# A change to a kernel

A Trainium2 kernel in raw Bass for eight cores. Each change is traced through the code before it is run; then its result is given, and at the end why.

## The inputs

From the reference program:

~~~python
kernel_name = 'mk_sandwich_d1_jaxref_2048_1ad3da'
def setup_inputs(seed: int = 0):
    np.random.seed(seed)
    _w = jnp.asarray
    def _L0_attn_setup():
        import jax, jax.numpy as jnp
        import numpy as np
        HIDDEN_DIM = 2048
        NUM_HEADS = 16
        HEAD_DIM = HIDDEN_DIM // NUM_HEADS
        key = jax.random.key(seed)
        ks = jax.random.split(key, 5)
        B, S, D = (1, 2048, HIDDEN_DIM)
        scale = 1.0 / np.sqrt(D)
        return {'x': jax.random.normal(ks[0], (B, S, D), dtype=jnp.float32), 'w_q': jax.random.normal(ks[1], (D, D), dtype=jnp.float32) * scale, 'w_k': jax.random.normal(ks[2], (D, D), dtype=jnp.float32) * scale, 'w_v': jax.random.normal(ks[3], (D, D), dtype=jnp.float32) * scale, 'w_o': jax.random.normal(ks[4], (D, D), dtype=jnp.float32) * scale}
    _L0_attn_in = _L0_attn_setup()
    def _L0_ffn_setup():
        import jax, jax.numpy as jnp
        import numpy as np
        DIM_IN = 2048
        DIM_HIDDEN = 8192
        key = jax.random.key(seed)
        k_x, k_g, k_u, k_d = jax.random.split(key, 4)
        s_in = 1.0 / np.sqrt(DIM_IN)
        s_hid = 1.0 / np.sqrt(DIM_HIDDEN)
        x = jax.random.normal(k_x, (4, 2048, DIM_IN), dtype=jnp.float32)
        w_gate = jax.random.uniform(k_g, (DIM_HIDDEN, DIM_IN), jnp.float32, -s_in, s_in)
        w_up = jax.random.uniform(k_u, (DIM_HIDDEN, DIM_IN), jnp.float32, -s_in, s_in)
        w_down = jax.random.uniform(k_d, (DIM_IN, DIM_HIDDEN), jnp.float32, -s_hid, s_hid)
        return {'x': x, 'w_gate': w_gate, 'w_up': w_up, 'w_down': w_down}
    _L0_ffn_in = _L0_ffn_setup()
    _d = {
        "L0_attn_x": _L0_attn_in["x"],
        "L0_attn_w_q": _L0_attn_in["w_q"],
        "L0_attn_w_k": _L0_attn_in["w_k"],
        "L0_attn_w_v": _L0_attn_in["w_v"],
        "L0_attn_w_o": _L0_attn_in["w_o"],
        "L0_ffn_w_gate": _L0_ffn_in["w_gate"],
        "L0_ffn_w_up": _L0_ffn_in["w_up"],
        "L0_ffn_w_down": _L0_ffn_in["w_down"],
    }
    _x0 = _d["L0_attn_x"]
    _d["L0_attn_x"] = jax.random.normal(jax.random.fold_in(jax.random.key(seed), 1), (4, 2048, 2048), dtype=_x0.dtype)
    del _x0
    return _d
~~~

## The kernel

This version passes the check below.

~~~python
import contextlib
import numpy as np
import concourse.bass as bass
import concourse.mybir as mybir
from concourse.bass_utils import run_bass_kernel_spmd
F32 = mybir.dt.float32
BF16 = mybir.dt.bfloat16
U8 = mybir.dt.uint8
AF = mybir.ActivationFunctionType
ALU = mybir.AluOpType
D = 2048
S = 2048
NQ = 1024
H = 16
NKC = 16
NTC = 16
NQC = 8
NHC = 64
EPS = 1e-5
QK = float(np.float32(1.0) / np.float32(np.sqrt(128.0)))
SH = 3.0
LN1T_O = 0
VT_O = 65536
OT_O = 131072
W_O = 163840
R_O = W_O + 12288
C_O = R_O + 34816
class Ctr:
    __slots__ = ("s", "n")
    def __init__(self, s):
        self.s = s
        self.n = 0
class Buf:
    __slots__ = ("h", "wid")
    def __init__(self, h, wid):
        self.h = h
        self.wid = wid
    def __call__(self, off, *dims):
        return bass.AP(self.h, off, [[self.wid, 128]] + [list(d) for d in dims])
    def r(self, off, n):
        return bass.AP(self.h, off, [[self.wid, 128], [1, n]])
def build_nc():
    nc = bass.Bass("TRN2", target_bir_lowering=False)
    xb = nc.dram_tensor("xb", [S, D], F32, kind="ExternalInput").ap()
    wq = nc.dram_tensor("wq", [H, 128, D], F32, kind="ExternalInput").ap()
    wk = nc.dram_tensor("wk", [H, 128, D], F32, kind="ExternalInput").ap()
    wv = nc.dram_tensor("wv", [4, 4, 128, D], F32, kind="ExternalInput").ap()
    wo = nc.dram_tensor("wo", [NKC, 128, D], F32, kind="ExternalInput").ap()
    wg = nc.dram_tensor("wg", [NHC, 128, D], F32, kind="ExternalInput").ap()
    wu = nc.dram_tensor("wu", [NHC, 128, D], F32, kind="ExternalInput").ap()
    wd = nc.dram_tensor("wd", [4, 16, 128, D], F32, kind="ExternalInput").ap()
    idn = nc.dram_tensor("idn", [128, 128], F32, kind="ExternalInput").ap()
    x2s = nc.dram_tensor("x2s", [NQ, D], F32).ap()
    out = nc.dram_tensor("out", [NQ, D], F32, kind="ExternalOutput").ap()
    es = contextlib.ExitStack()
    def at(name, off, wid, dt):
        with contextlib.ExitStack() as st:
            if off:
                st.enter_context(nc.sbuf_tensor("pad_" + name, [128, off], U8))
            h = st.enter_context(nc.sbuf_tensor(name, [128, wid], dt))
        return Buf(h, wid)
    PS = Buf(es.enter_context(nc.psum_tensor("ps", [128, 4096], F32)), 4096)
    LN1T = at("ln1t", LN1T_O, 32768, BF16)
    VT = at("vt", VT_O, 32768, BF16)
    OT = at("ot", OT_O, 16384, BF16)
    XS = at("xs", OT_O, 6144, F32)
    XN = at("xn", OT_O + 24576, 4096, BF16)
    W = at("w", W_O, 6144, BF16)
    WV = at("wvs", R_O, 16384, BF16)
    KT = at("kt", R_O, 4096, BF16)
    QT = at("qt", R_O + 8192, 2048, BF16)
    PT = at("pt", R_O + 12288, 5120, BF16)
    TA = at("ta", R_O + 22528, 1024, BF16)
    TB = at("tb", R_O + 24576, 1024, BF16)
    RB = at("rb", R_O + 26624, 1024, BF16)
    REC = at("rec", R_O + 28672, 512, F32)
    PVC = at("pvc", R_O + 30720, 1024, F32)
    TC0 = at("tc0", OT_O + 30720, 1024, BF16)
    IDENT = at("ident", C_O, 128, BF16)
    ONES = at("ones", C_O + 256, 128, BF16)
    ST = at("st", C_O + 512, 48, F32)
    MV = at("mv", C_O + 704, 8, F32)
    SDV = at("sdv", C_O + 736, 8, F32)
    FS = at("fs", C_O + 768, 192, F32)
    KON = at("kon", C_O + 1536, 2, F32)
    WO = [at("wo0", VT_O, 8192, BF16), at("wo1", VT_O + 16384, 8192, BF16),
          at("wo2", VT_O + 32768, 8192, BF16)]
    WOL = [at("wo12", W_O + 8192, 2048, BF16), at("wo13", W_O, 2048, BF16),
           at("wo14", LN1T_O + 12288, 2048, BF16), at("wo15", W_O + 4096, 2048, BF16)]
    XR = at("xr", LN1T_O + 16384, 6144, F32)
    XN3 = at("xn3", LN1T_O + 40960, 6144, BF16)
    TT = at("tt", LN1T_O + 53248, 2048, F32)
    LN3T = at("ln3t", R_O, 16384, BF16)
    WE = [at("we%d" % i, W_O + 4096 * i, 2048, BF16) for i in range(3)]
    WE += [at("we%d" % (3 + i), OT_O + 4096 * i, 2048, BF16) for i in range(3)]
    WX = [at("wx%d" % i, LN1T_O + 4096 * i, 2048, BF16) for i in range(3)]
    SIL = at("sil", OT_O + 12288, 2048, F32)
    RING = at("ring", OT_O, 16384, BF16)
    GA = at("ga", VT_O, 32768, BF16)
    GB = at("gb", LN1T_O, 32768, BF16)
    FO = at("fo", R_O, 12288, BF16)
    X2 = [at("x2_0", R_O + 24576, 2048, F32), at("x2_1", W_O, 2048, F32)]
    X2 += [at("x2_%d" % (2 + i), VT_O + 8192 * i, 2048, F32) for i in range(6)]
    def G(hc, off, n):
        return GA.r(1024 * hc + off, n) if hc < 32 else GB.r(1024 * (hc - 32) + off, n)
    def C(name):
        return Ctr(es.enter_context(nc.semaphore(name)))
    ops = {"t": [], "v": [], "s": [], "g": [], "y": []}
    past = {}
    def op(e, f, ctr=None, k=1):
        if ctr is None:
            ops[e].append(f)
            return None
        ctr.n += k
        ops[e].append(lambda eng, f=f, s=ctr.s, k=k: f(eng).then_inc(s, k))
        return ctr, ctr.n
    def wt(e, *toks):
        for tok in toks:
            if tok is None:
                continue
            c, v = tok
            if past.get((e, c), 0) >= v:
                continue
            past[(e, c)] = v
            ops[e].append(lambda eng, s=c.s, v=v: eng.wait_ge(s, v))
    def dma(e, dst, src, ctr):
        return op(e, lambda eng: eng.dma_start(dst, src), ctr, 16)
    def mm(dst, lhsT, rhs, start, stop, ctr=None):
        return op("t", lambda e: e.matmul(dst, lhsT, rhs, start=start, stop=stop), ctr)
    def act(dst, src, fn, ctr, bias=0.0, scale=1.0):
        return op("s", lambda e: e.activation(dst, src, fn, bias=bias, scale=scale), ctr)
    def copy_s(dst, src, ctr):
        return op("s", lambda e: e.activation(dst, src, AF.Copy), ctr)
    def tadd(dst, a, b, ctr):
        def f(e):
            with nc.allow_low_precision("bf16 softmax denominator tree"):
                return e.tensor_tensor(dst, a, b, ALU.add)
        return op("v", f, ctr)
    dI = C("dI")
    vK = C("vK")
    k_ident = dma("g", IDENT.r(0, 128), idn[:, :], dI)
    op("v", lambda e: e.memset(ONES.r(0, 128), 1.0))
    op("v", lambda e: e.memset(KON.r(0, 1), EPS))
    k_const = op("v", lambda e: e.memset(KON.r(1, 1), -SH), vK)
    wt("s", k_const)
    EPSC = KON.r(0, 1)
    NEGSH = KON.r(1, 1)
    dX = [C("dX%d" % i) for i in range(3)]
    dWV = [[C("dWV%d%d" % (i, c)) for c in range(4)] for i in range(2)]
    dW = [C("dW%d" % i) for i in range(3)]
    vB = C("vB")
    vM = C("vM")
    sSD = C("sSD")
    vRS = C("vRS")
    vXN = C("vXN")
    tT = C("tT")
    sT = C("sT")
    tV = C("tV")
    sV = C("sV")
    tG = C("tG")
    x_in, aggr, xnorm, xt_pe, lnt = {}, {}, {}, {}, {}
    bank_free = {b: None for b in range(8)}
    def x_load(tc):
        if tc >= 3:
            wt("y", xnorm[tc - 3])
        x_in[tc] = dma("y", XS.r((tc % 3) * 2048, 2048), xb[tc * 128:(tc + 1) * 128, :], dX[tc % 3])
    def row_aggr(p):
        wt("v", (vB, vB.n))
        return op("v", lambda e: e.bn_aggr(MV.r(p * 2, 2), ST.r(p * 24, 24)), vM)
    def row_rstd(p, tok):
        wt("s", tok)
        sd = act(SDV.r(p * 2, 1), MV.r(p * 2 + 1, 1), AF.Sqrt, sSD, bias=EPSC)
        wt("v", sd)
        rs = op("v", lambda e: e.reciprocal(SDV.r(p * 2 + 1, 1), SDV.r(p * 2, 1)), vRS)
        wt("v", rs)
        return rs
    def x_stats(tc):
        p, sl = tc % 2, tc % 3
        wt("v", x_in[tc], aggr.get(tc - 2))
        for c in range(4):
            op("v", lambda e, c=c: e.bn_stats(ST.r(p * 24 + c * 6, 6), XS.r(sl * 2048 + c * 512, 512)), vB)
        aggr[tc] = row_aggr(p)
    def x_norm(tc):
        p, sl = tc % 2, tc % 3
        row_rstd(p, aggr[tc])
        if tc >= 2:
            wt("v", xt_pe[tc - 2])
        xnorm[tc] = op("v", lambda e: e.tensor_scalar(
            XN.r(p * 2048, 2048), XS.r(sl * 2048, 2048), MV.r(p * 2, 1), SDV.r(p * 2 + 1, 1),
            ALU.subtract, ALU.mult), vXN)
    def x_transpose(tc):
        if tc == 0:
            wt("t", k_ident)
        wt("t", xnorm[tc])
        for q in range(4):
            wt("t", bank_free[q])
            for i in range(4):
                kc = 4 * q + i
                tok = mm(PS.r(q * 512 + i * 128, 128), XN.r((tc % 2) * 2048 + kc * 128, 128),
                         IDENT.r(0, 128), True, True, tT if i == 3 else None)
            wt("s", tok)
            bank_free[q] = copy_s(LN1T(4 * q * 2048 + tc * 128, (2048, 4), (1, 128)),
                                  PS(q * 512, (128, 4), (1, 128)), sT)
        xt_pe[tc] = tok
        lnt[tc] = bank_free[3]
    wv_in = {}
    def wv_load(g):
        for c in range(4):
            if g >= 2:
                wt("g", v_pe[(NTC - 1, g - 2)])
            wv_in[(g, c)] = dma("g", WV.r((g % 2) * 8192 + c * 2048, 2048), wv[g, c, :, :], dWV[g % 2][c])
    v_pe = {}
    v_sb = {}
    v_n = [0]
    def v_proj(tc, g):
        b = 4 + v_n[0] % 4
        v_n[0] += 1
        wt("t", lnt[tc], bank_free[b])
        for kc in range(NKC):
            if kc % 4 == 0:
                wt("t", wv_in[(g, kc // 4)])
            tok = mm(PS.r(b * 512, 512), LN1T.r(kc * 2048 + tc * 128, 128),
                     WV.r((g % 2) * 8192 + kc * 512, 512), kc == 0, kc == NKC - 1,
                     tV if kc == NKC - 1 else None)
        v_pe[(tc, g)] = tok
        wt("s", tok)
        bank_free[b] = v_sb[g] = copy_s(VT.r(g * 8192 + tc * 512, 512), PS.r(b * 512, 512), sV)
    w_in = {}
    w_done = {}
    def w_load(m):
        wt("g", w_done.get(m - 3))
        src = wq if m % 2 == 0 else wk
        w_in[m] = dma("g", W.r((m % 3) * 2048, 2048), src[m // 2, :, :], dW[m % 3])
    for tc in range(3):
        x_load(tc)
    wv_load(0)
    wv_load(1)
    for m in range(3):
        w_load(m)
    x_stats(0)
    x_stats(1)
    x_norm(0)
    x_transpose(0)
    x_load(3)
    x_stats(2)
    x_norm(1)
    for k in range(NTC):
        if k + 4 < NTC:
            x_load(k + 4)
        if k + 3 < NTC:
            x_stats(k + 3)
        if k + 2 < NTC:
            x_norm_later = k + 2
        else:
            x_norm_later = None
        if k == 0:
            x_transpose(1)
        if x_norm_later is not None:
            x_norm(x_norm_later)
        v_proj(k, 0)
        if k + 2 < NTC:
            x_transpose(k + 2)
        if k >= 4:
            v_proj(k - 4, 1)
    wv_load(2)
    for tc in range(12, NTC):
        v_proj(tc, 1)
    wv_load(3)
    for g in (2, 3):
        for tc in range(NTC):
            v_proj(tc, g)
    sG = C("sG")
    tS = C("tS")
    sE = C("sE")
    tPV = C("tPV")
    sPV = C("sPV")
    vT = C("vT")
    vR = C("vR")
    tD = C("tD")
    vRec = C("vRec")
    vO = C("vO")
    tO = C("tO")
    dWO = [C("dWO%d" % i) for i in range(7)]
    k_sb, q_sb = {}, {}
    rot = [0]
    def next_bank():
        rot[0] += 1
        return 6 + (rot[0] - 1) % 2
    def proj_group(h, gi):
        b = next_bank()
        m = 2 * h if gi < 2 else 2 * h + 1
        t0 = 512 * gi if gi < 2 else 512 * (gi - 2)
        for kc in range(NKC):
            if kc == 0:
                wt("t", bank_free[b], w_in[m])
            last = kc == NKC - 1
            tok = mm(PS.r(b * 512, 512), W.r((m % 3) * 2048 + kc * 128, 128),
                     LN1T.r(kc * 2048 + t0, 512), kc == 0, last, tG if last else None)
            if last:
                w_done[m] = tok
                wt("s", tok)
                if gi < 2:
                    dst = QT.r((h % 2) * 1024 + t0, 512)
                else:
                    dst = KT.r((h % 2) * 2048 + t0, 512)
                bank_free[b] = copy_s(dst, PS.r(b * 512, 512), sG)
                if gi < 2:
                    q_sb[(h, gi)] = bank_free[b]
                else:
                    k_sb[(h, gi - 2)] = bank_free[b]
            yield
    exp_tok, pv_tok, tree_tok, sum_tok, pvc_tok, o_tok = {}, {}, {}, {}, {}, {}
    def scores(h, i):
        pr = i % 2
        if i == 0:
            wt("t", q_sb[(h, 0)], q_sb[(h, 1)])
            wt("t", bank_free[0], bank_free[1])
        if i == 1:
            wt("t", bank_free[2], bank_free[3])
        if i % 4 == 0:
            wt("t", k_sb[(h, i // 4)])
        n = 16 * h + i
        if n >= 2:
            wt("t", exp_tok[n - 2])
        for hf in range(2):
            tok = mm(PS.r(pr * 1024 + hf * 512, 512), KT.r((h % 2) * 2048 + i * 128, 128),
                     QT.r((h % 2) * 1024 + hf * 512, 512), True, True, tS if hf else None)
        wt("s", tok)
        if n >= 5:
            wt("s", pv_tok[n - 5], tree_tok[(n - 5) // 2])
        exp_tok[n] = act(PT.r((n % 5) * 1024, 1024), PS.r(pr * 1024, 1024), AF.Exp, sE,
                         bias=NEGSH, scale=QK)
        bank_free[2 * pr] = bank_free[2 * pr + 1] = exp_tok[n]
    def pv(h, i):
        n = 16 * h + i
        if i == 0:
            wt("t", v_sb[h // 4], bank_free[4], bank_free[5])
        wt("t", exp_tok[n])
        for hf in range(2):
            tok = mm(PS.r((4 + hf) * 512, 512), VT.r((h // 4) * 8192 + i * 512 + (h % 4) * 128, 128),
                     PT.r((n % 5) * 1024 + hf * 512, 512), i == 0, i == 15, tPV if hf else None)
        pv_tok[n] = tok
        if i == 15:
            wt("s", tok)
            if h >= 1:
                wt("s", o_tok[(h - 1, 1)])
            pvc_tok[h] = copy_s(PVC.r(0, 1024), PS.r(2048, 1024), sPV)
            bank_free[4] = bank_free[5] = pvc_tok[h]
    def tree(h, i):
        n = 16 * h + i
        r = i // 4
        dst = TA if i % 4 == 1 else TB
        wt("v", exp_tok[n], (vT, vT.n), (vR, vR.n))
        tree_tok[n // 2] = tadd(dst.r(0, 1024), PT.r(((n - 1) % 5) * 1024, 1024),
                                PT.r((n % 5) * 1024, 1024), vT)
        if i % 4 != 3:
            return
        wt("v", tree_tok[n // 2])
        part = tadd((TC0 if r == 0 else TA).r(0, 1024), TA.r(0, 1024), TB.r(0, 1024), vT)
        if r == 0:
            return
        wt("v", part)
        if r == 1 and h >= 1:
            wt("v", den_tok[(h - 1, 1)])
        sum_tok[h] = tadd(RB.r(0, 1024), (TC0 if r == 1 else RB).r(0, 1024), TA.r(0, 1024), vR)
    den_tok = {}
    def denominators(h, hf, b):
        wt("t", sum_tok[h], bank_free[b])
        den_tok[(h, hf)] = tok = mm(PS.r(b * 512, 512), ONES.r(0, 128), RB.r(hf * 512, 512), True, True, tD)
        wt("v", tok, (vO, vO.n))
        bank_free[b] = rec = op("v", lambda e: e.reciprocal(REC.r(0, 512), PS.r(b * 512, 512)), vRec)
        wt("v", rec, pvc_tok[h])
        o_tok[(h, hf)] = op("v", lambda e: e.tensor_tensor(
            OT.r(h * 1024 + hf * 512, 512), PVC.r(hf * 512, 512), REC.r(0, 512), ALU.mult), vO)
    wo_in = {}
    def wo_load(c, tok):
        wt("g", tok)
        wo_in[c] = dma("g", WO[c](0, (2048, 4), (1, 2048)),
                       bass.AP(wo.tensor, c * 4 * 128 * D, [[D, 128], [128 * D, 4], [1, D]]), dWO[c])
    def wo_last(kc, tok):
        wt("g", tok)
        wo_in[kc] = dma("g", WOL[kc - 12].r(0, 2048), wo[kc, :, :], dWO[kc - 9])
    def wo_at(kc, j):
        return WO[kc // 4].r((kc % 4) * 2048 + j * 512, 512) if kc < 12 else WOL[kc - 12].r(j * 512, 512)
    o_pe = {}
    def o_bank(n):
        if n in (6, 7):
            return n - 6
        return [6, 7, 2, 3, 4, 5][(n if n < 6 else n - 8) % 6]
    def oproj(n, kc):
        qc, j = n // 4, n % 4
        b = o_bank(n)
        if kc == 0:
            wt("t", bank_free[b])
        wt("t", wo_in[kc // 4 if kc < 12 else kc], o_tok[(kc, 0 if qc < 4 else 1)])
        tok = mm(PS.r(b * 512, 512), OT.r(kc * 1024 + qc * 128, 128),
                 wo_at(kc, j), kc == 0, kc == NKC - 1,
                 tO if kc == NKC - 1 else None)
        if kc == NKC - 1:
            o_pe[n] = tok
    for gi in range(4):
        for _ in proj_group(0, gi):
            pass
    w_load(3)
    def fill_of(h):
        for hh, gi in ((h, 4), (h, 5), (h + 1, 0), (h + 1, 1), (h + 1, 2), (h + 1, 3)):
            if hh == H:
                break
            yield from proj_group(hh, gi)
            if gi == 5 and h + 2 < H:
                w_load(2 * h + 4)
            if gi == 1 and h + 2 < H:
                w_load(2 * h + 5)
            if gi == 5 and h == H - 2:
                wo_last(12, w_done[2 * h + 1])
            if gi == 1 and h == H - 2:
                wo_last(13, w_done[2 * h + 2])
            if gi == 5 and h == H - 1:
                wo_last(14, w_done[2 * h + 1])
                wo_last(15, w_done[2 * h + 1])
        if h == H - 1:
            for n in (0, 1):
                for kc in range(14):
                    oproj(n, kc)
                    yield
    FILL = [6, 6, 6, 6, 6, 6, 6, 6, 6, 6, 6, 6, 6, 6, 6, 6]
    LASTFILL = [4, 4, 4, 4, 4, 4, 4, 4, 3, 4, 3, 4, 3, 4, 3, 4]
    for h in range(H):
        fills = FILL if h < H - 1 else LASTFILL
        fill = fill_of(h)
        for i in range(16):
            scores(h, i)
            if h >= 1 and i in (3, 6):
                denominators(h - 1, 0 if i == 3 else 1, next_bank())
            for _ in range(fills[i]):
                next(fill, None)
            if i >= 2:
                pv(h, i - 2)
            elif h >= 1:
                pv(h - 1, 14 + i)
            if i % 2:
                tree(h, i)
            if i == 1 and h in (4, 8, 12):
                wo_load(h // 4 - 1, pv_tok[16 * h - 1])
        next(fill, None)
    oproj(0, 14)
    pv(H - 1, 14)
    oproj(1, 14)
    pv(H - 1, 15)
    for n in (2, 3):
        for kc in range(15):
            oproj(n, kc)
        denominators(H - 1, n - 2, n - 2)
    for kc in range(15):
        oproj(4, kc)
    dXR = [C("dXR%d" % i) for i in range(3)]
    dXS = [C("dXS%d" % i) for i in range(3)]
    vP = C("vP")
    sTT = C("sTT")
    vAd = C("vAd")
    vN3 = C("vN3")
    tT3 = C("tT3")
    sT3 = C("sT3")
    dWE = [C("dWE%d" % i) for i in range(9)]
    xr_in, x2_st, n3_tok, t3_pe, add_tok = {}, {}, {}, {}, {}
    ln3 = {}
    def xr_load(qc):
        sl = qc % 3
        if qc >= 3:
            wt("y", x2_st[qc - 3], n3_tok[qc - 3])
        else:
            wt("y", w_done[2 * H - 1])
        xr_in[qc] = dma("y", XR.r(sl * 2048, 2048), xb[qc * 128:(qc + 1) * 128, :], dXR[sl])
    def o_stats(n):
        b = o_bank(n)
        wt("v", o_pe[n])
        op("v", lambda e: e.bn_stats(ST.r((n % 4) * 6, 6), PS.r(b * 512, 512)), vB)
    def o_chain(qc):
        sl, p = qc % 3, qc % 2
        rs = row_rstd(0, row_aggr(0))
        nm = op("v", lambda e: e.tensor_scalar(MV.r(4, 1), MV.r(0, 1), SDV.r(1, 1), -1.0, ALU.mult, ALU.mult), vP)
        wt("s", nm)
        tt = []
        for j in range(4):
            n = 4 * qc + j
            wt("s", add_tok.get((qc - 1, j)))
            b = o_bank(n)
            tt.append(act(TT.r(j * 512, 512), PS.r(b * 512, 512), AF.Identity, sTT,
                          bias=MV.r(4, 1), scale=SDV.r(1, 1)))
            bank_free[b] = tt[-1]
        wt("v", xr_in[qc])
        def add(j):
            wt("v", tt[j])
            o = sl * 2048 + j * 512
            add_tok[(qc, j)] = op("v", lambda e: e.tensor_tensor(
                XR.r(o, 512), XR.r(o, 512), TT.r(j * 512, 512), ALU.add), vAd)
        def stats(j):
            wt("v", add_tok[(qc, j)])
            op("v", lambda e: e.bn_stats(ST.r(24 + j * 6, 6), XR.r(sl * 2048 + j * 512, 512)), vB)
        add(0)
        add(1)
        stats(0)
        add(2)
        stats(1)
        add(3)
        stats(2)
        stats(3)
        wt("y", add_tok[(qc, 3)])
        x2_st[qc] = dma("y", x2s[qc * 128:(qc + 1) * 128, :], XR.r(sl * 2048, 2048), dXS[sl])
    def o_norm(qc):
        sl = qc % 3
        row_rstd(1, row_aggr(1))
        if qc >= 3:
            wt("v", t3_pe[qc - 3])
        n3_tok[qc] = op("v", lambda e: e.tensor_scalar(
            XN3.r(sl * 2048, 2048), XR.r(sl * 2048, 2048), MV.r(2, 1), SDV.r(3, 1),
            ALU.subtract, ALU.mult), vN3)
        if qc + 3 < NQC:
            xr_load(qc + 3)
    def t3(qc, q):
        b = q % 2
        wt("t", n3_tok[qc], bank_free[b])
        for i in range(4):
            kc = 4 * q + i
            tok = mm(PS.r(b * 512 + i * 128, 128), XN3.r((qc % 3) * 2048 + kc * 128, 128),
                     IDENT.r(0, 128), True, True, tT3 if i == 3 else None)
        t3_pe[qc] = tok
        wt("s", tok)
        bank_free[b] = copy_s(LN3T(4 * q * 1024 + qc * 128, (1024, 4), (1, 128)),
                              PS(b * 512, (128, 4), (1, 128)), sT3)
        ln3[qc] = bank_free[b]
    we_in, we_done = {}, {}
    def we_buf(m):
        return WX[m] if m < 3 else WE[m % 6]
    def we_load(m, tok=None):
        wt("g", tok, we_done.get(m - 6) if m >= 9 else None)
        src = wg if m % 2 == 0 else wu
        we_in[m] = dma("g", we_buf(m).r(0, 2048), src[m // 2, :, :], dWE[m if m < 3 else 3 + m % 6])
    for qc in range(3):
        xr_load(qc)
    for m in range(3):
        we_load(m, w_done[2 * H - 1])
    for n in range(5):
        oproj(n, 15)
        o_stats(n)
        if n == 3:
            o_chain(0)
    t3_at = [(qc, q) for qc in range(NQC) for q in range(4)]
    for n in range(5, 4 * NQC):
        qc, j = n // 4, n % 4
        if n >= 10:
            t3(*t3_at.pop(0))
        for kc in range(NKC):
            oproj(n, kc)
        o_stats(n)
        if j == 1:
            o_norm(qc - 1)
        if j == 3:
            o_chain(qc)
    o_norm(NQC - 1)
    for m in range(3, 9):
        we_load(m, o_pe[4 * NQC - 1])
    tE = C("tE")
    sS = C("sS")
    vG = C("vG")
    e_n = [0]
    sil_free = {}
    e_pe = [None]
    def eproj(hc, kind, hf, banks):
        m = 2 * hc + kind
        b = banks[e_n[0] % len(banks)]
        e_n[0] += 1
        wt("t", we_in[m], bank_free[b], ln3[4 * hf + 3])
        for kc in range(NKC):
            last = kc == NKC - 1
            tok = mm(PS.r(b * 512, 512), we_buf(m).r(kc * 128, 128),
                     LN3T.r(kc * 1024 + hf * 512, 512), kc == 0, last, tE if last else None)
        we_done[m] = e_pe[0] = tok
        return b, tok
    def gated(hc, hf, gb, ub):
        sl = (2 * hc + hf) % 4
        wt("s", gb[1], sil_free.get(sl))
        bank_free[gb[0]] = sil = act(SIL.r(sl * 512, 512), PS.r(gb[0] * 512, 512), AF.Silu, sS)
        wt("v", ub[1], sil)
        bank_free[ub[0]] = sil_free[sl] = op("v", lambda e: e.tensor_tensor(
            G(hc, hf * 512, 512), SIL.r(sl * 512, 512), PS.r(ub[0] * 512, 512), ALU.mult), vG)
        return sil_free[sl]
    B6 = [2, 3, 4, 5, 6, 7]
    B8 = [0, 1, 2, 3, 4, 5, 6, 7]
    for hf in range(2):
        for hc in range(3):
            if hf == 0 and hc:
                t3(*t3_at.pop(0))
            gb = eproj(hc, 0, hf, B6)
            if hf == 0:
                t3(*t3_at.pop(0))
            ub = eproj(hc, 1, hf, B6)
            if hf == 0:
                t3(*t3_at.pop(0))
            gated(hc, hf, gb, ub)
        if hf == 0:
            while t3_at:
                t3(*t3_at.pop(0))
    for m in range(9, 12):
        we_load(m)
    e_n[0] = 0
    for hc in range(3, NHC):
        if hc == 32:
            for qc in range(NQC):
                wt("v", x2_st[qc])
        gbs = [eproj(hc, 0, hf, B8) for hf in range(2)]
        ubs = [eproj(hc, 1, hf, B8) for hf in range(2)]
        for hf in range(2):
            g_tok = gated(hc, hf, gbs[hf], ubs[hf])
        for m in (2 * hc + 6, 2 * hc + 7):
            if m < 2 * NHC:
                we_load(m)
    dRG = [C("dRG%d" % i) for i in range(8)]
    dX2s = [C("dY%d" % i) for i in range(NQC)]
    dO = [C("dO%d" % i) for i in range(NQC)]
    tF = C("tF")
    tFq = C("tFq")
    sF = C("sF")
    vF = C("vF")
    sX = C("sX")
    vY = C("vY")
    SLOT = [5, 6, 7, 0, 1, 2, 3, 4]
    ring_in, ring_done = {}, {}
    def ring_load(n):
        if n < 3:
            wt("g", o_pe[4 * NQC - 1])
        elif n < 8:
            wt("g", e_pe[0], g_tok)
        else:
            wt("g", ring_done[n - 8])
        ring_in[n] = dma("g", RING.r(SLOT[n % 8] * 2048, 2048), wd[n // 16, n % 16, :, :], dRG[n % 8])
    def x2_load(qc, tok):
        wt("y", tok, x2_st[qc])
        return dma("y", X2[qc].r(0, 2048), x2s[qc * 128:(qc + 1) * 128, :], dX2s[qc])
    for n in range(8):
        ring_load(n)
    x2_in = {0: x2_load(0, e_pe[0]), 1: x2_load(1, e_pe[0])}
    def fmm(j, n, i, qc, ctr=None):
        hc = 4 * (n % 16) + i
        return mm(PS.r(qc * 512, 512), G(hc, qc * 128, 128), RING.r(SLOT[n % 8] * 2048 + i * 512, 512),
                  hc == 0, hc == NHC - 1, ctr)
    for j in range(4):
        X = 2 if j < 3 else 6
        for q in range(16 - X):
            n = 16 * j + q
            wt("t", ring_in[n])
            for i in range(4):
                for qc in range(NQC):
                    if q == 0 and i == 0:
                        wt("t", bank_free[qc])
                        if j == 0 and qc == 0:
                            wt("t", g_tok)
                    tok = fmm(j, n, i, qc, tFq if (i == 3 and qc == NQC - 1) else None)
            ring_done[n] = tok
            if n + 8 < 64:
                ring_load(n + 8)
            if j == 3 and q in (3, 5):
                for qc in ((2, 3, 4, 5) if q == 3 else (6, 7)):
                    x2_in[qc] = x2_load(qc, tok)
        for q in range(16 - X, 16):
            wt("t", ring_in[16 * j + q])
        for qc in range(NQC):
            for q in range(16 - X, 16):
                n = 16 * j + q
                for i in range(4):
                    end = q == 15 and i == 3
                    tok = fmm(j, n, i, qc, tF if end else (tFq if qc == NQC - 1 and i == 3 else None))
                if qc == NQC - 1:
                    ring_done[n] = tok
            done = tok
            wt("v", done)
            st = op("v", lambda e, qc=qc, j=j: e.bn_stats(FS.r(qc * 24 + j * 6, 6), PS.r(qc * 512, 512)), vB)
            if j < 3:
                wt("s", st)
                bank_free[qc] = copy_s(FO.r(qc * 1536 + j * 512, 512), PS.r(qc * 512, 512), sF)
                continue
            p = qc % 2
            wt("v", st)
            ag = op("v", lambda e, qc=qc, p=p: e.bn_aggr(MV.r(p * 2, 2), FS.r(qc * 24, 24)), vM)
            row_rstd(p, ag)
            nm = op("v", lambda e, p=p: e.tensor_scalar(
                MV.r(4 + p, 1), MV.r(p * 2, 1), SDV.r(p * 2 + 1, 1), -1.0, ALU.mult, ALU.mult), vP)
            wt("s", nm, x2_in[qc])
            halves = [(1536, 512), (0, 768), (768, 768)]
            xs = [act(X2[qc].r(o, w), X2[qc].r(o, w), AF.Identity, sX, bias=MV.r(4 + p, 1)) for o, w in halves]
            wt("v", (sF, sF.n))
            for (o, w), t in zip(halves, xs):
                wt("v", t)
                src = PS.r(qc * 512, 512) if o == 1536 else FO.r(qc * 1536 + o, w)
                y_tok = op("v", lambda e, o=o, w=w, src=src, p=p, qc=qc: e.scalar_tensor_tensor(
                    X2[qc].r(o, w), src, SDV.r(p * 2 + 1, 1), X2[qc].r(o, w), ALU.mult, ALU.add), vY)
            wt("y", y_tok)
            dma("y", out[qc * 128:(qc + 1) * 128, :], X2[qc].r(0, 2048), dO[qc])
        if j < 3:
            for n in (16 * j + 14, 16 * j + 15):
                ring_load(n + 8)
    for qc in range(NQC):
        wt("y", (dO[qc], 16))
    with nc.Block() as block:
        @block.tensor
        def _(eng):
            for f in ops["t"]:
                f(eng)
        @block.vector
        def _(eng):
            for f in ops["v"]:
                f(eng)
        @block.scalar
        def _(eng):
            for f in ops["s"]:
                f(eng)
        @block.gpsimd
        def _(eng):
            for f in ops["g"]:
                f(eng)
        @block.sync
        def _(eng):
            for f in ops["y"]:
                f(eng)
    es.close()
    return nc
_NC_CACHE = [None]
def _layouts(w_q, w_k, w_v, w_o, w_gate, w_up, w_down):
    def rows(wm, n):
        return np.ascontiguousarray(wm.reshape(n, 128, NKC, 128).transpose(0, 3, 2, 1)).reshape(n, 128, D)
    wv_t = np.ascontiguousarray(
        w_v.reshape(4, 512, 4, 4, 128).transpose(0, 2, 4, 3, 1)).reshape(4, 4, 128, D)
    wo_t = np.ascontiguousarray(w_o.reshape(D, NKC, 128).transpose(1, 2, 0))
    wd_t = np.ascontiguousarray(
        w_down.reshape(4, 512, 16, 4, 128).transpose(0, 2, 4, 3, 1)).reshape(4, 16, 128, D)
    return rows(w_q, H), rows(w_k, H), wv_t, wo_t, rows(w_gate, NHC), rows(w_up, NHC), wd_t
def kernel(L0_attn_x, L0_attn_w_q, L0_attn_w_k, L0_attn_w_v, L0_attn_w_o,
           L0_ffn_w_gate, L0_ffn_w_up, L0_ffn_w_down):
    x = np.asarray(L0_attn_x, dtype=np.float32)
    wq_t, wk_t, wv_t, wo_t, wg_t, wu_t, wd_t = _layouts(
        np.asarray(L0_attn_w_q, np.float32), np.asarray(L0_attn_w_k, np.float32),
        np.asarray(L0_attn_w_v, np.float32), np.asarray(L0_attn_w_o, np.float32),
        np.asarray(L0_ffn_w_gate, np.float32), np.asarray(L0_ffn_w_up, np.float32),
        np.asarray(L0_ffn_w_down, np.float32))
    if _NC_CACHE[0] is None:
        _NC_CACHE[0] = build_nc()
    nc = _NC_CACHE[0]
    shared = {"wq": wq_t, "wk": wk_t, "wv": wv_t, "wo": wo_t, "wg": wg_t, "wu": wu_t, "wd": wd_t,
              "idn": np.eye(128, dtype=np.float32)}
    in_maps = []
    for core in range(8):
        b, half = core // 2, core % 2
        own = x[b, half * NQ:(half + 1) * NQ, :]
        oth = x[b, (1 - half) * NQ:(2 - half) * NQ, :]
        m = dict(shared)
        m["xb"] = np.ascontiguousarray(np.concatenate([own, oth], axis=0))
        in_maps.append(m)
    res = run_bass_kernel_spmd(nc, in_maps, core_ids=list(range(8)))
    full = np.empty((4, S, D), np.float32)
    for core in range(8):
        b, half = core // 2, core % 2
        full[b, half * NQ:(half + 1) * NQ, :] = res.results[core]["out"]
    return full
~~~

## The check

Each version is built for the chip and then run in the instruction-level simulator with its race detector on. The run must end, and the outputs must be finite and agree with the reference within bounds. A version can fail by a data race, a semaphore race, a deadlock, NaN or inf, wrong values, a read of memory that it has not written, or a refusal by the build. The simulator fills memory that was never written with NaN and refuses most reads of bytes that still belong to an earlier tile. The race detector takes semaphore waits and drains, with what follows from them, as order. Queue order serves between TensorE's matmuls and transposes, except in the row-tile case below; on another engine it does not order a compute instruction's write after an earlier compute instruction's read, whatever the distance. It also counts as data races, when nothing orders them, two engines on one PSUM bank and 32-partition quadrant, reads included; two matmuls from different row tiles of one tiling mode into one bank and quadrant; and two Pool instructions in which different Q7 cores both read or both write the same 16 partitions, the cores being counted from each operand's start partition. A wait on an engine's compute instruction covers its earlier compute instructions. Most reads of SBUF or PSUM bytes last written under another tensor's name are refused, padding included.

## Change 1, to the kernel above

~~~diff
--- before.py
+++ after.py
@@ -63,7 +63,8 @@
     LN1T = at("ln1t", LN1T_O, 32768, BF16)
     VT = at("vt", VT_O, 32768, BF16)
     OT = at("ot", OT_O, 16384, BF16)
-    XS = at("xs", OT_O, 6144, F32)
+    XS = [at("xs%d" % i, o, 2048, F32) for i, o in enumerate(
+        (OT_O, OT_O + 8192, OT_O + 16384, VT_O + 49152, VT_O + 57344))]
     XN = at("xn", OT_O + 24576, 4096, BF16)
     W = at("w", W_O, 6144, BF16)
     WV = at("wvs", R_O, 16384, BF16)
@@ -145,7 +146,7 @@
     wt("s", k_const)
     EPSC = KON.r(0, 1)
     NEGSH = KON.r(1, 1)
-    dX = [C("dX%d" % i) for i in range(3)]
+    dX = [C("dX%d" % i) for i in range(5)]
     dWV = [[C("dWV%d%d" % (i, c)) for c in range(4)] for i in range(2)]
     dW = [C("dW%d" % i) for i in range(3)]
     vB = C("vB")
@@ -161,9 +162,9 @@
     x_in, aggr, xnorm, xt_pe, lnt = {}, {}, {}, {}, {}
     bank_free = {b: None for b in range(8)}
     def x_load(tc):
-        if tc >= 3:
-            wt("y", xnorm[tc - 3])
-        x_in[tc] = dma("y", XS.r((tc % 3) * 2048, 2048), xb[tc * 128:(tc + 1) * 128, :], dX[tc % 3])
+        if tc >= 5:
+            wt("y", xnorm[tc - 5])
+        x_in[tc] = dma("y", XS[tc % 5].r(0, 2048), xb[tc * 128:(tc + 1) * 128, :], dX[tc % 5])
     def row_aggr(p):
         wt("v", (vB, vB.n))
         return op("v", lambda e: e.bn_aggr(MV.r(p * 2, 2), ST.r(p * 24, 24)), vM)
@@ -175,18 +176,18 @@
         wt("v", rs)
         return rs
     def x_stats(tc):
-        p, sl = tc % 2, tc % 3
+        p, xs = tc % 2, XS[tc % 5]
         wt("v", x_in[tc], aggr.get(tc - 2))
         for c in range(4):
-            op("v", lambda e, c=c: e.bn_stats(ST.r(p * 24 + c * 6, 6), XS.r(sl * 2048 + c * 512, 512)), vB)
+            op("v", lambda e, c=c: e.bn_stats(ST.r(p * 24 + c * 6, 6), xs.r(c * 512, 512)), vB)
         aggr[tc] = row_aggr(p)
     def x_norm(tc):
-        p, sl = tc % 2, tc % 3
+        p, xs = tc % 2, XS[tc % 5]
         row_rstd(p, aggr[tc])
         if tc >= 2:
             wt("v", xt_pe[tc - 2])
         xnorm[tc] = op("v", lambda e: e.tensor_scalar(
-            XN.r(p * 2048, 2048), XS.r(sl * 2048, 2048), MV.r(p * 2, 1), SDV.r(p * 2 + 1, 1),
+            XN.r(p * 2048, 2048), xs.r(0, 2048), MV.r(p * 2, 1), SDV.r(p * 2 + 1, 1),
             ALU.subtract, ALU.mult), vXN)
     def x_transpose(tc):
         if tc == 0:
@@ -204,69 +205,79 @@
         xt_pe[tc] = tok
         lnt[tc] = bank_free[3]
     wv_in = {}
-    def wv_load(g):
+    def wv_load(g, after=(None, None, None, None)):
         for c in range(4):
             if g >= 2:
                 wt("g", v_pe[(NTC - 1, g - 2)])
+            wt("g", after[c])
             wv_in[(g, c)] = dma("g", WV.r((g % 2) * 8192 + c * 2048, 2048), wv[g, c, :, :], dWV[g % 2][c])
     v_pe = {}
     v_sb = {}
-    v_n = [0]
-    def v_proj(tc, g):
-        b = 4 + v_n[0] % 4
-        v_n[0] += 1
-        wt("t", lnt[tc], bank_free[b])
-        for kc in range(NKC):
-            if kc % 4 == 0:
-                wt("t", wv_in[(g, kc // 4)])
+    v_bank = {}
+    def v_part(tc, g, c):
+        if c == 0:
+            v_bank[(tc, g)] = 4 + len(v_bank) % 4
+            wt("t", lnt[tc], bank_free[v_bank[(tc, g)]])
+        b = v_bank[(tc, g)]
+        wt("t", wv_in[(g, c)])
+        for kc in range(4 * c, 4 * c + 4):
             tok = mm(PS.r(b * 512, 512), LN1T.r(kc * 2048 + tc * 128, 128),
                      WV.r((g % 2) * 8192 + kc * 512, 512), kc == 0, kc == NKC - 1,
                      tV if kc == NKC - 1 else None)
-        v_pe[(tc, g)] = tok
-        wt("s", tok)
+        if c == 3:
+            v_pe[(tc, g)] = tok
+    def v_out(tc, g):
+        b = v_bank[(tc, g)]
+        wt("s", v_pe[(tc, g)])
         bank_free[b] = v_sb[g] = copy_s(VT.r(g * 8192 + tc * 512, 512), PS.r(b * 512, 512), sV)
+    def v_proj(tc, g):
+        for c in range(4):
+            v_part(tc, g, c)
+        v_out(tc, g)
     w_in = {}
     w_done = {}
     def w_load(m):
         wt("g", w_done.get(m - 3))
         src = wq if m % 2 == 0 else wk
         w_in[m] = dma("g", W.r((m % 3) * 2048, 2048), src[m // 2, :, :], dW[m % 3])
-    for tc in range(3):
+    def x_norm_behind(tc):
+        if tc < NTC:
+            x_stats(tc)
+        x_norm(tc - 1)
+        if tc + 4 < NTC:
+            x_load(tc + 4)
+    for tc in range(5):
         x_load(tc)
     wv_load(0)
-    wv_load(1)
+    x_stats(0)
+    for tc in range(4):
+        x_norm_behind(tc + 1)
+        x_transpose(tc)
+        if tc:
+            for t in range(tc):
+                v_part(t, 0, tc - 1)
+            for c in range(tc):
+                v_part(tc, 0, c)
+    for tc in (4, 5):
+        x_norm_behind(tc + 1)
+        x_transpose(tc)
+        for t in (2 * tc - 8, 2 * tc - 7):
+            v_part(t, 0, 3)
+            v_out(t, 0)
+    x_norm_behind(7)
+    for k in range(4, NTC):
+        if k + 2 < NTC:
+            x_transpose(k + 2)
+        v_proj(k, 0)
+        if k + 4 <= NTC:
+            x_norm_behind(k + 4)
+    wv_load(1, [x_in[tc] for tc in (7, 9, 11, 13)])
+    wt("g", x_in[NTC - 1])
     for m in range(3):
         w_load(m)
-    x_stats(0)
-    x_stats(1)
-    x_norm(0)
-    x_transpose(0)
-    x_load(3)
-    x_stats(2)
-    x_norm(1)
-    for k in range(NTC):
-        if k + 4 < NTC:
-            x_load(k + 4)
-        if k + 3 < NTC:
-            x_stats(k + 3)
-        if k + 2 < NTC:
-            x_norm_later = k + 2
-        else:
-            x_norm_later = None
-        if k == 0:
-            x_transpose(1)
-        if x_norm_later is not None:
-            x_norm(x_norm_later)
-        v_proj(k, 0)
-        if k + 2 < NTC:
-            x_transpose(k + 2)
-        if k >= 4:
-            v_proj(k - 4, 1)
-    wv_load(2)
-    for tc in range(12, NTC):
-        v_proj(tc, 1)
-    wv_load(3)
-    for g in (2, 3):
+    for g in (1, 2, 3):
+        if g >= 2:
+            wv_load(g)
         for tc in range(NTC):
             v_proj(tc, g)
     sG = C("sG")
@@ -423,8 +434,8 @@
                 for kc in range(14):
                     oproj(n, kc)
                     yield
-    FILL = [6, 6, 6, 6, 6, 6, 6, 6, 6, 6, 6, 6, 6, 6, 6, 6]
-    LASTFILL = [4, 4, 4, 4, 4, 4, 4, 4, 3, 4, 3, 4, 3, 4, 3, 4]
+    FILL = [6, 5, 5, 6, 5, 5, 8, 8, 6, 5, 5, 6, 5, 5, 8, 8]
+    LASTFILL = [6, 5, 5, 6, 5, 5, 3, 3, 3, 3, 3, 3, 3, 3, 2, 2]
     for h in range(H):
         fills = FILL if h < H - 1 else LASTFILL
         fill = fill_of(h)
@@ -480,14 +491,14 @@
         rs = row_rstd(0, row_aggr(0))
         nm = op("v", lambda e: e.tensor_scalar(MV.r(4, 1), MV.r(0, 1), SDV.r(1, 1), -1.0, ALU.mult, ALU.mult), vP)
         wt("s", nm)
-        tt = []
-        for j in range(4):
+        tt = {}
+        for j in ((2, 3, 0, 1) if qc == 1 else range(4)):
             n = 4 * qc + j
             wt("s", add_tok.get((qc - 1, j)))
             b = o_bank(n)
-            tt.append(act(TT.r(j * 512, 512), PS.r(b * 512, 512), AF.Identity, sTT,
-                          bias=MV.r(4, 1), scale=SDV.r(1, 1)))
-            bank_free[b] = tt[-1]
+            tt[j] = act(TT.r(j * 512, 512), PS.r(b * 512, 512), AF.Identity, sTT,
+                          bias=MV.r(4, 1), scale=SDV.r(1, 1))
+            bank_free[b] = tt[j]
         wt("v", xr_in[qc])
         def add(j):
             wt("v", tt[j])
@@ -585,26 +596,23 @@
         bank_free[ub[0]] = sil_free[sl] = op("v", lambda e: e.tensor_tensor(
             G(hc, hf * 512, 512), SIL.r(sl * 512, 512), PS.r(ub[0] * 512, 512), ALU.mult), vG)
         return sil_free[sl]
-    B6 = [2, 3, 4, 5, 6, 7]
+    B6 = [6, 7, 2, 3, 4, 5]
     B8 = [0, 1, 2, 3, 4, 5, 6, 7]
     for hf in range(2):
-        for hc in range(3):
+        for hc in range(4):
             if hf == 0 and hc:
                 t3(*t3_at.pop(0))
             gb = eproj(hc, 0, hf, B6)
-            if hf == 0:
+            if hf == 0 and t3_at:
                 t3(*t3_at.pop(0))
             ub = eproj(hc, 1, hf, B6)
-            if hf == 0:
+            if hf == 0 and t3_at and hc in (1, 2):
                 t3(*t3_at.pop(0))
             gated(hc, hf, gb, ub)
-        if hf == 0:
-            while t3_at:
-                t3(*t3_at.pop(0))
-    for m in range(9, 12):
+    for m in range(9, 14):
         we_load(m)
     e_n[0] = 0
-    for hc in range(3, NHC):
+    for hc in range(4, NHC):
         if hc == 32:
             for qc in range(NQC):
                 wt("v", x2_st[qc])
@@ -644,24 +652,27 @@
         hc = 4 * (n % 16) + i
         return mm(PS.r(qc * 512, 512), G(hc, qc * 128, 128), RING.r(SLOT[n % 8] * 2048 + i * 512, 512),
                   hc == 0, hc == NHC - 1, ctr)
+    late = [b for pair in (gbs, ubs) for b, _ in pair]
+    early = [b for b in range(8) if b not in late] + late
     for j in range(4):
-        X = 2 if j < 3 else 6
+        X = 2 if j < 3 else 7
         for q in range(16 - X):
             n = 16 * j + q
             wt("t", ring_in[n])
             for i in range(4):
-                for qc in range(NQC):
+                for qc in (early if j == q == i == 0 else range(NQC)):
                     if q == 0 and i == 0:
                         wt("t", bank_free[qc])
-                        if j == 0 and qc == 0:
-                            wt("t", g_tok)
                     tok = fmm(j, n, i, qc, tFq if (i == 3 and qc == NQC - 1) else None)
             ring_done[n] = tok
             if n + 8 < 64:
                 ring_load(n + 8)
-            if j == 3 and q in (3, 5):
-                for qc in ((2, 3, 4, 5) if q == 3 else (6, 7)):
-                    x2_in[qc] = x2_load(qc, tok)
+            if j == 3 and q == 8:
+                wt("y", ring_in[63])
+                for qc in range(2, NQC):
+                    x2_in[qc] = x2_load(qc, ring_done[16 * j + 5])
+        if j == 0:
+            wt("t", g_tok)
         for q in range(16 - X, 16):
             wt("t", ring_in[16 * j + q])
         for qc in range(NQC):
@@ -686,21 +697,25 @@
             nm = op("v", lambda e, p=p: e.tensor_scalar(
                 MV.r(4 + p, 1), MV.r(p * 2, 1), SDV.r(p * 2 + 1, 1), -1.0, ALU.mult, ALU.mult), vP)
             wt("s", nm, x2_in[qc])
-            halves = [(1536, 512), (0, 768), (768, 768)]
-            xs = [act(X2[qc].r(o, w), X2[qc].r(o, w), AF.Identity, sX, bias=MV.r(4 + p, 1)) for o, w in halves]
-            wt("v", (sF, sF.n))
-            for (o, w), t in zip(halves, xs):
-                wt("v", t)
-                src = PS.r(qc * 512, 512) if o == 1536 else FO.r(qc * 1536 + o, w)
-                y_tok = op("v", lambda e, o=o, w=w, src=src, p=p, qc=qc: e.scalar_tensor_tensor(
+            hi = act(X2[qc].r(1024, 1024), X2[qc].r(1024, 1024), AF.Identity, sX, bias=MV.r(4 + p, 1))
+            wt("v", (sF, sF.n), x2_in[qc])
+            def scaled(o, w, src, p=p, qc=qc):
+                return op("v", lambda e: e.scalar_tensor_tensor(
                     X2[qc].r(o, w), src, SDV.r(p * 2 + 1, 1), X2[qc].r(o, w), ALU.mult, ALU.add), vY)
-            wt("y", y_tok)
-            dma("y", out[qc * 128:(qc + 1) * 128, :], X2[qc].r(0, 2048), dO[qc])
+            lo = scaled(0, 1024, FO.r(qc * 1536, 1024))
+            wt("s", lo)
+            lo = act(X2[qc].r(0, 1024), X2[qc].r(0, 1024), AF.Identity, sX, bias=MV.r(4 + p, 1))
+            wt("v", hi)
+            scaled(1024, 512, FO.r(qc * 1536 + 1024, 512))
+            hi = scaled(1536, 512, PS.r(qc * 512, 512))
+            for o, tok in ((0, lo), (1024, hi)):
+                wt("y", tok)
+                dma("y", out[qc * 128:(qc + 1) * 128, o:o + 1024], X2[qc].r(o, 1024), dO[qc])
         if j < 3:
             for n in (16 * j + 14, 16 * j + 15):
                 ring_load(n + 8)
     for qc in range(NQC):
-        wt("y", (dO[qc], 16))
+        wt("y", (dO[qc], 32))
     with nc.Block() as block:
         @block.tensor
         def _(eng):
~~~

### Trace

1. The diff in order.
- `XS` becomes five tensors, three in the OT bytes and two at `VT_O+49152` and `VT_O+57344`. `dX` grows to 5, and `x_load`, `x_stats` and `x_norm` index `tc % 5`.
- `wv_load` gains `after`. `v_proj` is split into `v_part` and `v_out` over banks 4-7. The prologue is rewritten, and the g=1 projections move after g=0.
- `FILL` and `LASTFILL` change.
- `o_chain` takes the order (2,3,0,1) for qc=1.
- `B6` is rotated, the early gate/up loop runs `range(4)`, the `t3` pops are rearranged and the `while t3_at` drain is removed. Preloads become m=9..13 and the main loop starts at 4.
- The down projection gets an `early` bank order, X=7 at j=3, one block of `x2_load`, a moved `g_tok` wait and a two-part output with `dO` at 32.

2. XS space and ownership. Slots 3 and 4 cover VT bytes 49152..65535, which is exactly VT group g=3 (16384 bytes per group). Could a copy to VT g=3 meet a live XS read? `v_proj(tc,3)` follows `x_transpose(15)`, for which PE waited on `xnorm[15]`, and the ACT copy waits on `tV` from PE. The chain orders it. `WO[2]` ends at byte 49152 and does not touch the slots at all.

3. XS reuse. `x_norm_behind(tc)` issues stats(tc), norm(tc-1), load(tc+4). Load 5 waits on `xnorm[0]`, load 10 on `xnorm[5]`, load 15 on `xnorm[10]`. Calls run 1..4, 5, 6, 7, then 8..16, so norms 0..15 all occur. Norm(6) in call 7 needs `xt_pe[4]`, already set; norm(15) in call 16 (k=12) needs `xt_pe[13]`, which precedes it; transpose 15 comes at k=13. Is MV slot p overwritten by aggr(tc) while norm(tc-2) reads it? `wt("v", (vB, vB.n))` waits for bn_stats issued after that norm, and a wait covers earlier instructions of the engine. Closed.

4. Split V groups. tc=1 issues parts (0,0),(1,0). tc=2 issues part 1 of 0 and 1, and parts 0,1 of 2. tc=3 issues part 2 of 0..2, and parts 0..2 of 3. tc=4 and 5 issue part 3 and `v_out` for 0,1 and 2,3. `4 + len(v_bank) % 4` is taken before insertion, giving banks 4,5,6,7; tile 4 returns to bank 4 behind its `bank_free`. The four open groups sit in different banks, so no start flag clears another group's bits (the Trainium skill, PSUM page: the zero region is one bank).

5. `wv_load(1, ...)` makes Pool wait on `x_in[7]`, i.e. dX[2] at 32. Could load 12 help meet it? Load 12 waits on `xnorm[7]`, which follows load 7 in full. The other waits, 9, 11, 13 and 15, have the same shape. `wv_load(3)` at g=3 finds `v_pe[(15,1)]`.

6. Fill counts. FILL: 6+5+5+6+5+5+8+8=48, twice 96, equal to six groups of 16. The denominators at i=3 and i=6 come after 16 and 32 fills, so no projection group is open when `next_bank` is called. LASTFILL: 32+24+4=60, equal to 32 + 28. `oproj(0,0)` is fill 33, after the last denominators of head 14, and waits on `bank_free[6]`. Balanced.

7. `o_chain(1)`. The sTT values become 5,6 for j=2,3 and 7,8 for j=0,1. DVE waits 7 then 8, which covers 5 and 6. The later write of `MV.r(4,1)` is behind value 8. Safe.

8. Gate/up buffers. m=0..7 are used in the early loop: WX0..2, then WE3,4,5,0,1, all loaded by `range(3,9)`. m=9..13 wait on `we_done[3..7]`; hc=4 then loads 14 and 15. No gap in weights.

9. The t3 work list. Who writes all of LN3T before hf=1 reads it? `t3_at` has 8*4=32 entries. The unchanged loop pops once for each n=10..31, which is 22, leaving (5,2),(5,3),(6,0..3),(7,0..3): ten. In the new hf=0 loop:
- hc=0: no leading pop, one between the projections, none after: 1.
- hc=1: one leading, one between, one after: 3, total 4.
- hc=2: 3, total 7.
- hc=3: one leading, one between, none after as `hc in (1, 2)` is false: 2, total 9.

The removed lines `while t3_at: t3(*t3_at.pop(0))` were the ones that took any remainder. With hf=1 every pop is off, and no later line pops. Entry (7,3) is never issued.

10. Does the build catch it? `wt("t", ..., ln3[4 * hf + 3])` with hf=1 reads `ln3[7]`, which t3(7,0), (7,1) and (7,2) have set. The key exists, so nothing is raised and the wait passes after q=2.

11. The missing bytes. t3(7,3) would write kc=12..15, columns 896..1023. In LN3T, element 12*1024+896=13184 is byte 26368, so kc=12 leaves R_O+26368..26623 unwritten. Those bytes were last written as TB (24576..26623). kc=13 starts at 28416 in RB, kc=14 at 30464 in REC, kc=15 at 32512 in PVC. The first hf=1 projection, hc=0, reads `LN3T.r(kc * 1024 + hf * 512, 512)`; at kc=12 it covers elements 12800..13311, including that hole. The read meets bytes of another tensor's name.

12. The remaining places. At j=0 the bank waits include the last `ubs` token, which is the final vG, so G is complete. X2[2..7] cover GA hc 0..23, read by q≤5, matching `ring_done[16*j+5]`. `ring_in[63]` exists from q=7 before its use at q=8. Tail slots 57..63 are seven of eight. Two output DMAs per qc match 32. These hold.

13. Weighing: the prologue, fills and tail close. The lost transpose (7,3) is certain on every schedule, and is met at the first second-half gate projection, long before an output could be compared. The forecast is a refused read of bytes still holding TB's data; wrong values would follow only were that read let through.

Verdict before the run: it reads memory that it has not written, or goes out of bounds (chance of passing: 3 in 100).

### Result

The version read memory that it had not written, or went out of bounds.

~~~text
RuntimeError: Attempt to read data for sbuf tensor ln3t (id: 80) accessed memory that's potentially conflicting with
  - tb (line 60, 
~~~

## Trying a fix

Steps 9 to 11 found it. The message names `ln3t` as the tensor read and `tb` as a conflicting owner, then is cut after "line 60,". The hole left by `t3(7,3)` fits `tb`. A tenth pop, after the `hc=3` up projection, must precede the `hf=1` reads.

~~~diff
--- before.py
+++ after.py
@@ -607,5 +607,5 @@
                 t3(*t3_at.pop(0))
             ub = eproj(hc, 1, hf, B6)
-            if hf == 0 and t3_at and hc in (1, 2):
+            if hf == 0 and t3_at and hc:
                 t3(*t3_at.pop(0))
             gated(hc, hf, gb, ub)
~~~

The pops become 1+3+3+3, which is the ten entries left, so `t3(7,3)` fills the last columns and `ln3[7]` becomes its copy, on which the `hf=1` projections wait. It uses bank 1, outside `B6`, behind `bank_free[1]`, and waits for nothing issued later. The remaining risk is a second fault, in the prologue or the tail, that the early stop hid; the recounted waits there close. Chance of passing: 92 in 100.

The patched version passed the check.

The run confirms the tenth pop: the refusal is gone and no second fault shows in the simulator; the patched version was not run on a chip. It cures the fault, since the missing columns are now written and `ln3[7]` stands for the last copy. Nothing of the change is given up: the rotated `B6`, the four-step early loop and the removed drain stay. The other hunks passed together, none proven alone.

## Why change 1 failed

The rule that decides the case is the checker's: most reads of SBUF or PSUM bytes last written under another tensor's name are refused, and this projection's read of `LN3T` is one of them. Before the change, `while t3_at:` protected these lines: it took the last two entries after eight pops in the hf=0 loop, whatever the conditions inside had left. By the code a chip would take stale attention data for `kc=12..15` into the gate and up projections of the last 128 of each core's 1024 rows; that was not run.

The trace in hindsight. The trace reached the real cause before the run; steps 9, 10 and 11 decide it and hold. The patched version differs from the failing one only by the tenth pop and passes the same check. That bears out, as far as the simulator goes, the closings in steps 2 to 8 and 12: XS placement, split V groups, fill counts, `o_chain` order and the two-part output. Two details there are loose, though the closings stand. In step 8 only m=3..7 of the early loop come from `range(3,9)`; m=0..2 are loaded by the earlier `for m in range(3)`. In step 5 only the wait for load 9 has a later load on its semaphore, as load 7 has; loads 11, 13 and 15 are the last on theirs.

To carry over. When a work list is popped at fixed places and the loop that drained its remainder is removed, count entries against pops, conditions included. A completion token overwritten per step does not show that the last step was issued.
